# A change to a kernel

A Trainium2 kernel in Tile for eight cores. Each change is traced through the code before it is run; then its result is given, and at the end why.

## The inputs

From the reference program:

~~~python
kernel_name = 'mk_seq_preln_d1_jaxref_r8_e00280'
~~~

The reference program's inputs, by name, type and shape, before any split over the cores:

~~~text
L0_attn_x: bfloat16 [4, 1024, 128]
L0_attn_w_qkv: bfloat16 [128, 384]
L0_attn_b_qkv: bfloat16 [384]
L0_attn_w_out: bfloat16 [128, 128]
L0_attn_b_out: bfloat16 [128]
L0_attn_w1_rpe: bfloat16 [1, 32]
L0_attn_b1_rpe: bfloat16 [32]
L0_attn_w2_rpe: bfloat16 [32, 16]
L0_attn_b2_rpe: bfloat16 [16]
L0_ffn_router_w: bfloat16 [8, 128]
L0_ffn_w_gate: bfloat16 [8, 128, 256]
L0_ffn_w_up: bfloat16 [8, 128, 256]
L0_ffn_w_down: bfloat16 [8, 256, 128]
~~~

## The kernel

This version passes the check below.

~~~python
import contextlib
import numpy as np
import concourse.bass as bass
from concourse import mybir
F32 = mybir.dt.float32
BF16 = mybir.dt.bfloat16
U32 = mybir.dt.uint32
ACT = mybir.ActivationFunctionType
ALU = mybir.AluOpType
ET = mybir.EngineType
H = 16
LMAX = float(np.log1p(1023.0))
POOL_UNITS = (16, 26, 29, 33, 35, 49, 52, 55)
POOL_AV = (19, 29, 33, 36, 38, 53, 56, 59)
TR = 896
NW = 640
def input_shard_spec():
    return {}
def _bf16(a):
    import ml_dtypes
    return np.asarray(a, np.float32).astype(ml_dtypes.bfloat16)
def _consts(nc):
    def grp(off):
        r = np.concatenate([np.arange(NW) + off, np.arange(NW) + 512 + off]).astype(np.float32)
        rel = (np.sign(r) * np.log1p(np.abs(r))).astype(np.float32)
        return np.repeat(rel.reshape(2, 1, NW), 32, axis=1).reshape(64, NW)
    r = np.arange(2048, dtype=np.float32) - 1023
    rels = (np.sign(r) * np.log1p(np.abs(r))).astype(np.float32).reshape(1, 2048)
    relc = np.concatenate([grp(-511), grp(-1023), grp(1)], axis=0)
    hm = np.zeros((128, 16), np.float32)
    for h in range(H):
        hm[8 * h : 8 * h + 8, h] = 1.0 / np.sqrt(8.0)
    pack = np.concatenate(
        [np.eye(128, dtype=np.float32), hm, np.tile(np.arange(8, dtype=np.float32), (128, 1))], axis=1
    )
    z = np.zeros((128, 128))
    return (
        nc.inline_tensor(np.ascontiguousarray(relc), name="relc"),
        nc.inline_tensor(np.ascontiguousarray(pack), name="cpack"),
        nc.inline_tensor(rels, name="rels"),
        nc.inline_tensor(_bf16(np.concatenate([np.eye(128), np.eye(128)[::-1], z, np.eye(128), z], axis=1)), name="identb"),
    )
def _rep(ap, n):
    return bass.AP(ap.tensor, ap.offset, [[0, n]] + [list(d) for d in ap.ap])
def kernel(tc, ins, outs):
    nc = tc.nc
    out = outs[0]
    x = ins["L0_attn_x"]
    xf = x.rearrange("b t c -> (b t) c")
    relc_d, cpack_d, rels_d, identb_d = _consts(nc)
    fr_d = nc.dram_tensor("fr", [16, 2048], F32)
    eg_d = [nc.dram_tensor("eg0", [32, NW], BF16), nc.dram_tensor("eg1", [32, NW], BF16)]
    with contextlib.ExitStack() as es:
        cst = es.enter_context(tc.tile_pool(name="cst", bufs=1))
        wk = es.enter_context(tc.tile_pool(name="wk", bufs=3))
        pp = es.enter_context(tc.tile_pool(name="pp", bufs=16))
        pq = es.enter_context(tc.tile_pool(name="pq", bufs=4))
        ps = es.enter_context(tc.tile_pool(name="ps", bufs=3, space=bass.MemoryType.PSUM))
        pm = es.enter_context(tc.tile_pool(name="pm", bufs=1, space=bass.MemoryType.PSUM))
        po = es.enter_context(tc.tile_pool(name="po", bufs=1, space=bass.MemoryType.PSUM))
        mano = es.enter_context(contextlib.ExitStack())
        mano.enter_context(tc.manual_schedule(engines={ET.DVE, ET.Pool, ET.SP}))
        def psS(dtype=F32):
            return ps.tile([128, 1024 if dtype == F32 else 2048], dtype, tag="S", name="S")
        def psM(dtype=F32):
            return pm.tile([128, 512 if dtype == F32 else 1024], dtype, tag="M", name="M")
        def ct(shape, dtype, name):
            return cst.tile(shape, dtype, name=name)
        relo = ct([64, NW], F32, "relo")
        relt = ct([128, NW], F32, "relt")
        xt = ct([128, 8, 128], BF16, "xt")
        pid = nc.sync.partition_id()
        half = pid % 2
        t0 = pid * 512
        t1 = (pid // 2) * 1024 + (512 - half * 512)
        nc.sync.dma_start(out=xt[:, 0, :], in_=xf[bass.ds(t0, 128), :])
        nc.sync.dma_start(
            out=xt[:, 1:4, :], in_=xf[bass.ds(t0 + 128, 384), :].rearrange("(n p) c -> p n c", p=128)
        )
        nc.sync.dma_start(
            out=xt[:, 4:8, :], in_=xf[bass.ds(t1, 512), :].rearrange("(n p) c -> p n c", p=128)
        )
        nc.sync.dma_start(out=relt[64:128, :], in_=relc_d[bass.ds(half * 64 + 64, 64), :])
        wout = ct([128, 128], BF16, "wout")
        bout = ct([1, 128], BF16, "bout")
        rwb = ct([128, 8], BF16, "rwb")
        nc.sync.dma_start(out=wout[:], in_=ins["L0_attn_w_out"][:, :])
        nc.sync.dma_start(out=bout[:], in_=ins["L0_attn_b_out"].rearrange("(o c) -> o c", o=1))
        nc.sync.dma_start(out=rwb[:], in_=ins["L0_ffn_router_w"].rearrange("e d -> d e"))
        w1c = ct([128, 1], BF16, "w1c")
        b1c = ct([128, 1], BF16, "b1c")
        w2c = ct([128, 16], BF16, "w2c")
        b2c = ct([32, 1], BF16, "b2c")
        wqkv = ct([128, 384], BF16, "wqkv")
        identbj = ct([128, 640], BF16, "identb_s")
        bqk = ct([128, 3], BF16, "bqk")
        nc.scalar.dma_start(out=relo[:], in_=relc_d[0:64, :])
        nc.scalar.dma_start(out=w1c[:], in_=_rep(ins["L0_attn_w1_rpe"].rearrange("o h -> h o"), 4))
        nc.scalar.dma_start(out=b1c[:], in_=_rep(ins["L0_attn_b1_rpe"].rearrange("(h o) -> h o", o=1), 4))
        warm = ct([1, 2], F32, "warm")
        warm2 = ct([1, 2], F32, "warm2")
        nc.vector.memset(warm[:], 0.5)
        nc.scalar.activation(out=warm2[:], in_=warm[:], func=ACT.Exp)
        nc.scalar.dma_start(out=wqkv[:], in_=ins["L0_attn_w_qkv"][:, :])
        nc.scalar.dma_start(out=bqk[:], in_=ins["L0_attn_b_qkv"].rearrange("(k p) -> p k", p=128))
        identb = identbj[:, 0:128]
        identj = identbj[:, 128:256]
        nc.gpsimd.dma_start(out=identbj[:, 0:256], in_=identb_d[:, 0:256])
        nc.gpsimd.dma_start(out=w2c[:], in_=_rep(ins["L0_attn_w2_rpe"][:, :], 4))
        nc.gpsimd.dma_start(out=b2c[:], in_=_rep(ins["L0_attn_b2_rpe"].rearrange("(h o) -> h o", o=1), 2))
        nhalf = ct([128, 8], F32, "nhalf")
        nc.vector.memset(nhalf[:], -0.5)
        inve = ct([128, 2, 2], F32, "inve")
        nc.vector.memset(inve[:], float(np.exp(-1.0)))
        ones1 = ct([1, 128], BF16, "ones1")
        nc.vector.memset(ones1[:], 1.0)
        w2b = ct([128, 2, 16], F32, "w2b")
        nc.vector.memset(w2b[:], 0.0)
        vaug = ct([128, 8, H, 9], BF16, "vaug")
        nc.vector.memset(vaug[:], 1.0)
        w1f = ct([128, 1], F32, "w1f")
        b1f = ct([128, 1], F32, "b1f")
        b2f = ct([32, 1], F32, "b2f")
        w2h = ct([128, 2, 16], BF16, "w2h")
        cpack = ct([128, 152], F32, "cpack_s")
        nc.gpsimd.dma_start(out=cpack[:], in_=cpack_d[:, :])
        warmp = ct([1, 2], F32, "warmp")
        nc.gpsimd.tensor_tensor(out=warmp[:], in0=warm[:], in1=warm[:], op=ALU.pow)
        identf = cpack[:, 0:128]
        hmask = cpack[:, 128:144]
        iota8 = cpack[:, 144:152]
        nc.vector.tensor_copy(out=w1f[:], in_=w1c[:])
        nc.vector.tensor_copy(out=b1f[:], in_=b1c[:])
        def rpe_weights():
            for c in range(4):
                s = slice(32 * c, 32 * c + 32)
                nc.vector.tensor_copy(out=w2b[s, c % 2, :], in_=w2c[s, :])
            nc.vector.tensor_copy(out=b2f[:], in_=b2c[:])
            nc.gpsimd.tensor_copy(out=w2h[:], in_=w2b[:])
        hid = ct([128, NW], F32, "hid")
        egs = [ct([32, NW], BF16, "egs0"), ct([32, NW], BF16, "egs1")]
        tab = [ct([128, H, TR], BF16, "tab0"), ct([128, H, TR], BF16, "tab1")]
        def bias_hid(reg, rel):
            s = slice(64 * reg, 64 * reg + 64)
            nc.scalar.activation(out=hid[s, :], in_=rel, func=ACT.Relu, scale=w1f[s, :], bias=b1f[s, :])
        def bias_mm0(f, a, b):
            for c in range(a, b):
                nc.tensor.matmul(
                    out=f[0:32, 128 * c : 128 * c + 128],
                    lhsT=w2b[0:64].rearrange("p a b -> p (a b)"),
                    rhs=hid[0:64, 128 * c : 128 * c + 128],
                    start=True,
                    stop=True,
                )
        hhi = ct([128, NW], BF16, "hhi")
        hlo = ct([128, NW], BF16, "hlo")
        def bias_split():
            s = slice(64, 128)
            nc.gpsimd.tensor_copy(out=hhi[s, :], in_=hid[s, :])
            nc.gpsimd.tensor_tensor(out=hlo[s, :], in0=hid[s, :], in1=hhi[s, :], op=ALU.subtract)
        def bias_mm_split(a, b):
            s = slice(64, 128)
            f = psM()
            for i, hh in enumerate((hhi, hlo)):
                nc.tensor.matmul(
                    out=f[0:32, 0 : b - a],
                    lhsT=w2h[s].rearrange("p a b -> p (a b)"),
                    rhs=hh[s, a:b],
                    start=(i == 0),
                    stop=(i == 1),
                )
            return f
        def bias_exp(reg, f, a=0, b=NW):
            nc.scalar.activation(out=egs[reg][:, a:b], in_=f[0:32, 0 : b - a], func=ACT.Exp, bias=b2f[:])
        def bias_out(reg):
            (nc.sync, nc.scalar)[reg].dma_start(out=eg_d[reg][:, :], in_=egs[reg][:])
        def table(reg, c0, c1, h0=0, h1=H):
            g = c0 // 512
            src = eg_d[reg][16 * g + h0 : 16 * g + h1, c0 - 512 * g : c1 - 512 * g]
            src = bass.AP(src.tensor, src.offset, [[1, 128]] + [list(d) for d in src.ap])
            nc.sync.dma_start(out=tab[reg][:, h0:h1, c0:c1], in_=src)
        st = ct([128, 8, 6], F32, "st")
        mv = ct([128, 8, 2], F32, "mv")
        ve = ct([128, 8], F32, "ve")
        rstd = ct([128, 8], F32, "rstd")
        xn = ct([128, 8, 128], BF16, "xn")
        xnT = ct([128, 1024], BF16, "xnT")
        def ln_bn(n):
            nc.vector.bn_stats(out=st[:, n, :], in_=xt[:, n, :])
            nc.vector.bn_aggr(out=mv[:, n, :], in_=st[:, n, :])
        def ln_rstd(a, b):
            nc.vector.tensor_scalar(
                out=ve[:, a:b], in0=mv[:, a:b, 1], scalar1=1e-5, scalar2=None, op0=ALU.add
            )
            nc.gpsimd.tensor_tensor(out=rstd[:, a:b], in0=ve[:, a:b], in1=nhalf[:, a:b], op=ALU.pow)
        def ln_apply(a, b):
            for n in range(a, b):
                nc.vector.tensor_scalar(
                    out=xn[:, n, :],
                    in0=xt[:, n, :],
                    scalar1=mv[:, n, 0:1],
                    scalar2=rstd[:, n : n + 1],
                    op0=ALU.subtract,
                    op1=ALU.mult,
                )
        def ln_transpose(a, b):
            tp = psM(BF16)
            for n in range(a, b):
                nc.tensor.transpose(out=tp[:, 128 * (n - a) : 128 * (n - a) + 128], in_=xn[:, n, :], identity=identj)
            return tp
        KT = ct([128, 1024], BF16, "KT")
        qT = ct([128, 512], BF16, "qT")
        qexp = ct([128, H, 4, 128], BF16, "qexp")
        bf = ct([128, 1], F32, "bf")
        gmask = ct([128, 32], F32, "gmask")
        def mm_k(ps_, a, b):
            nc.tensor.matmul(out=ps_, lhsT=wqkv[:, 128:256], rhs=xnT[:, 128 * a : 128 * b], start=True, stop=True)
        def mm_q(ps_, a, b):
            nc.tensor.matmul(out=ps_, lhsT=wqkv[:, 0:128], rhs=xnT[:, 128 * a : 128 * b], start=True, stop=True)
        def mm_v(ps_, a, b):
            for n in range(a, b):
                nc.tensor.matmul(
                    out=ps_[:, 128 * (n - a) : 128 * (n - a) + 128],
                    lhsT=xnT[:, 128 * n : 128 * n + 128],
                    rhs=wqkv[:, 256:384],
                    start=True,
                    stop=True,
                )
        def ev_q(ps_, a, b):
            n = b - a
            nc.scalar.activation(
                out=qT[:, 128 * a : 128 * b].rearrange("p (n c) -> p n c", n=n),
                in_=ps_.rearrange("p (n c) -> p n c", n=n)[:, :, ::-1],
                func=ACT.Identity,
                bias=bf[:],
            )
        def ev_v(ps_, a, b):
            nc.scalar.copy(
                out=vaug[:, a:b, :, 0:8].rearrange("p n h d -> p (n h) d"),
                in_=ps_.rearrange("p (m d) -> p m d", d=8),
            )
        def q_mask(h, a, b, eng=None):
            o_ = qexp[:, h, a:b, :].rearrange("p n c -> p (n c)")
            i_ = qT[:, 128 * a : 128 * b]
            if eng is nc.scalar:
                nc.scalar.activation(out=o_, in_=i_, func=ACT.Copy, scale=hmask[:, h : h + 1])
            else:
                (eng or nc.vector).tensor_scalar(
                    out=o_, in0=i_, scalar1=hmask[:, h : h + 1], scalar2=None, op0=ALU.mult
                )
        O_tiles = {}
        gens, head01 = [], []
        pend_mul, pend_av, pend_pool = [], [], []
        def kb_of(kp_, k):
            return (3, 7)[kp_ // 2] - 2 * (kp_ % 2) - k
        def unit_qk(qt, kp_, k, o):
            S = psS()
            kb = kb_of(kp_, k)
            for i in range(2):
                nc.tensor.matmul(
                    out=S[:, 512 * i : 512 * i + 512],
                    lhsT=KT[:, 128 * kb : 128 * kb + 128],
                    rhs=qexp[:, 8 * o + 4 * i : 8 * o + 4 * i + 4, qt, :],
                    start=True,
                    stop=True,
                )
            return S
        def unit_exp(qt, kp_, k, o, S):
            P = pp.tile([128, 8, 128], BF16, tag="P", name="P")
            nc.scalar.activation(out=P[:], in_=S[:], func=ACT.Exp)
            pend_mul.append(((qt, kp_, k, o), P))
        def do_mul(pool=False):
            key, P = pend_mul.pop(-1 if pool else 0)
            qt, kp_, k, o = key
            c0 = 128 * (qt + 2 * (kp_ % 2) + k)
            (nc.gpsimd if pool else nc.vector).tensor_tensor(
                out=P[:], in0=P[:], in1=tab[kp_ // 2][:, 8 * o : 8 * o + 8, c0 : c0 + 128], op=ALU.mult
            )
            (pend_pool if pool else pend_av).append((key, P))
        av_count = {}
        def do_av(pend=None):
            (qt, kp_, k, o), P2 = (pend or pend_av).pop(0)
            if qt not in O_tiles:
                O_tiles[qt] = po.tile([128, H, 9], F32, tag="O", name="O")
                av_count[qt] = 0
            O = O_tiles[qt]
            for hh in range(8):
                h = 8 * o + hh
                nc.tensor.matmul(
                    out=O[:, h, :],
                    lhsT=P2[:, hh, :],
                    rhs=vaug[:, kb_of(kp_, k), h, :],
                    start=(av_count[qt] == 0 and hh == 0),
                    stop=(av_count[qt] >= 14),
                    skip_group_check=True,
                )
            av_count[qt] += 1
            if av_count[qt] == 16:
                norm(O_tiles.pop(qt), onp[:, qt, :].rearrange("p (h d) -> p h d", h=H))
                if qt % 2:
                    gens.append(head(qt - 1, onp[:, qt - 1 : qt + 1, :], xtb[:, qt - 1 : qt + 1, :], qt == 3))
                    if qt == 1:
                        head01.append(gens[-1])
        onp = ct([128, 4, 128], BF16, "onp")
        x2s = ct([128, 4, 128], F32, "x2s")
        x2h = ct([128, 4, 2, 128], BF16, "x2h")
        xTb = ct([128, 4, 128], BF16, "xTb")
        xg = ct([128, 8, 4, 128], BF16, "xg")
        def norm(O, on):
            rec = wk.tile([128, H], F32, name="rec")
            nc.vector.reciprocal(out=rec[:], in_=O[:, :, 8])
            nc.vector.tensor_tensor(
                out=on,
                in0=O[:, :, 0:8],
                in1=rec[:].rearrange("p (h o) -> p h o", o=1).to_broadcast([128, H, 8]),
                op=ALU.mult,
            )
        def head(q, on, xres, last):
            cp = nc.scalar.copy if last else nc.vector.tensor_copy
            two = lambda ap: ap.rearrange("p (n c) -> p n c", n=2)
            t1 = psM(BF16)
            for j in range(2):
                nc.tensor.transpose(out=t1[:, 128 * j : 128 * j + 128], in_=on[:, j, :], identity=identb)
            yield
            onT = wk.tile([128, 256], BF16, name="onT")
            cp(out=onT[:], in_=t1[:, 0:256])
            yp = psM()
            for j in range(2):
                o_ = yp[:, 128 * j : 128 * j + 128]
                nc.tensor.matmul(out=o_, lhsT=onT[:, 128 * j : 128 * j + 128], rhs=wout[:], start=True, stop=True)
            yield
            x2 = x2s[:, q : q + 2, :]
            nc.vector.tensor_tensor(out=x2, in0=two(yp[:, 0:256]), in1=xres, op=ALU.add)
            st2 = wk.tile([128, 2, 6], F32, name="st2")
            mv2 = wk.tile([128, 2, 2], F32, name="mv2")
            for j in range(2):
                nc.vector.bn_stats(out=st2[:, j, :], in_=x2s[:, q + j, :])
                nc.vector.bn_aggr(out=mv2[:, j, :], in_=st2[:, j, :])
            rs2 = wk.tile([128, 2], F32, name="rs2")
            ve2 = wk.tile([128, 2], F32, name="ve2")
            nc.vector.tensor_scalar(out=ve2[:], in0=mv2[:, :, 1], scalar1=1e-5, scalar2=None, op0=ALU.add)
            nc.gpsimd.tensor_tensor(out=rs2[:], in0=ve2[:], in1=nhalf[:, 0:2], op=ALU.pow)
            yield
            xn2 = wk.tile([128, 2, 128], F32, name="xn2")
            t2 = psM()
            for j in range(2):
                nc.vector.tensor_scalar(
                    out=xn2[:, j, :],
                    in0=x2s[:, q + j, :],
                    scalar1=mv2[:, j, 0:1],
                    scalar2=rs2[:, j : j + 1],
                    op0=ALU.subtract,
                    op1=ALU.mult,
                )
                nc.tensor.transpose(out=t2[:, 128 * j : 128 * j + 128], in_=xn2[:, j, :], identity=identf)
            yield
            xTf = wk.tile([128, 256], F32, name="xTf")
            cp(out=xTf[:], in_=t2[:, 0:256])
            nc.gpsimd.tensor_copy(out=xTb[:, q : q + 2, :], in_=two(xTf[:]))
            lp = psM()
            for j in range(2):
                nc.tensor.matmul(
                    out=lp[:, 8 * j : 8 * j + 8], lhsT=xTf[:, 128 * j : 128 * j + 128], rhs=rwf[:], start=True, stop=True
                )
            yield
            lg = wk.tile([128, 16], F32, name="lg")
            nc.vector.tensor_copy(out=lg[:], in_=lp[:, 0:16])
            mx = wk.tile([128, 2, 8], F32, name="mx")
            ix = wk.tile([128, 2, 8], U32, name="ix")
            for j in range(2):
                nc.vector.max(out=mx[:, j, :], in_=lg[:, 8 * j : 8 * j + 8])
                nc.vector.max_index(out=ix[:, j, :], in_max=mx[:, j, :], in_values=lg[:, 8 * j : 8 * j + 8])
            ex = wk.tile([128, 2, 2], F32, name="ex")
            nc.gpsimd.tensor_tensor(out=ex[:], in0=inve[:], in1=mx[:, :, 0:2], op=ALU.pow)
            ixf = wk.tile([128, 2, 2], F32, name="ixf")
            nc.vector.tensor_copy(out=ixf[:], in_=ix[:, :, 0:2])
            e0 = wk.tile([128, 2, 2, 8], F32, name="e0")
            nc.vector.tensor_tensor(
                out=e0[:].rearrange("p n k e -> p (n k) e"),
                in0=iota8.rearrange("p (o e) -> p o e", o=1).to_broadcast([128, 4, 8]),
                in1=ixf[:].rearrange("p n (k o) -> p (n k) o", o=1).to_broadcast([128, 4, 8]),
                op=ALU.is_equal,
            )
            yield 0
            sg = wk.tile([128, 2, 2], F32, name="sg")
            sm = wk.tile([128, 2, 1], F32, name="sm")
            nc.vector.tensor_scalar(out=sg[:], in0=ex[:], scalar1=1.0, scalar2=None, op0=ALU.add)
            nc.vector.reciprocal(out=sg[:], in_=sg[:])
            nc.vector.scalar_tensor_tensor(
                out=sm[:], in0=sg[:, :, 0:1], scalar=1e-10, in1=sg[:, :, 1:2], op0=ALU.add, op1=ALU.add
            )
            nc.vector.reciprocal(out=sm[:], in_=sm[:])
            nc.vector.tensor_tensor(out=sg[:], in0=sg[:], in1=sm[:].to_broadcast([128, 2, 2]), op=ALU.mult)
            nc.vector.tensor_tensor(
                out=e0[:].rearrange("p n k e -> p (n k) e"),
                in0=e0[:].rearrange("p n k e -> p (n k) e"),
                in1=sg[:].rearrange("p n (k o) -> p (n k) o", o=1).to_broadcast([128, 4, 8]),
                op=ALU.mult,
            )
            ge = wk.tile([128, 2, 8], BF16, name="ge")
            nc.vector.tensor_tensor(out=ge[:], in0=e0[:, :, 0, :], in1=e0[:, :, 1, :], op=ALU.add)
            if last:
                yield 1
            def gates(gb, half_, j):
                for i in range(4):
                    nc.tensor.matmul(
                        out=gb[:, 128 * i : 128 * i + 128],
                        lhsT=ge[:, j, 4 * half_ + i : 4 * half_ + i + 1].to_broadcast([128, 128]),
                        rhs=identb,
                        start=True,
                        stop=True,
                    )
            def gated(gb, half_, j, via=False):
                if via:
                    gs = wk.tile([128, 512], BF16, name="gsb")
                    nc.scalar.copy(out=gs[:], in_=gb[:, 0:512])
                    gb = gs
                nc.vector.tensor_tensor(
                    out=xg[:, 4 * half_ : 4 * half_ + 4, q + j, :],
                    in0=gb[:, 0:512].rearrange("p (e t) -> p e t", e=4),
                    in1=xTb[:, q + j : q + j + 1, :].to_broadcast([128, 4, 128]),
                    op=ALU.mult,
                )
            def residual():
                nc.gpsimd.tensor_copy(out=x2h[:, q : q + 2, 0, :], in_=x2s[:, q : q + 2, :])
                nc.gpsimd.tensor_tensor(
                    out=x2h[:, q : q + 2, 1, :],
                    in0=x2s[:, q : q + 2, :],
                    in1=x2h[:, q : q + 2, 0, :],
                    op=ALU.subtract,
                )
            if last:
                residual()
                gb0, gb1 = psM(), po.tile([128, 512], F32, tag="O", name="gb1")
                gates(gb0, 0, 0)
                gates(gb1, 0, 1)
                yield 2
                gated(gb1, 0, 1, True)
                gated(gb0, 0, 0)
                for j in range(2):
                    gb0 = psM()
                    gates(gb0, 1, j)
                    yield
                    gated(gb0, 1, j, j == 1)
                return
            for half_ in range(2):
                for j in range(2):
                    gb = psM()
                    gates(gb, half_, j)
                    yield
                    gated(gb, half_, j)
            residual()
        def pairs(ap, b):
            return ap.rearrange("p (m b) -> p b m", b=2)[:, b, :]
        u01 = ct([128, 8, 512], BF16, "u01")
        def up(out, q, e):
            for k in range(2):
                nc.tensor.matmul(
                    out=out[:, 256 * k : 256 * k + 256],
                    lhsT=wu[:, e, 128 * k : 128 * k + 128],
                    rhs=xg[:, e, q : q + 2, :].rearrange("p n t -> p (n t)"),
                    start=True,
                    stop=True,
                )
        def ups():
            for e in range(8):
                ub = psM()
                up(ub, 0, e)
                yield
                nc.vector.tensor_copy(out=u01[:, e, :], in_=ub[:])
        def silus(q, i):
            g = psS()
            for jj in range(4):
                nc.tensor.matmul(
                    out=g[:, 256 * jj : 256 * jj + 256],
                    lhsT=wg[:, 2 * i + jj // 2, 128 * (jj % 2) : 128 * (jj % 2) + 128],
                    rhs=xTb[:, q : q + 2, :].rearrange("p n t -> p (n t)"),
                    start=True,
                    stop=True,
                )
            th = pp.tile([128, 2, 512], BF16, tag="P", name="th")
            nc.scalar.activation(out=th[:].rearrange("p a b -> p (a b)"), in_=g[:], func=ACT.Silu)
            return th
        def ffn(q, Y, yout, ths, copies=(), hook=None):
            cnt = [0]
            def acc(lhs, rhs, last):
                for b in range(2):
                    nc.tensor.matmul(
                        out=Y[:, 128 * b : 128 * b + 128],
                        lhsT=pairs(lhs, b),
                        rhs=rhs,
                        start=(cnt[0] == 0),
                        stop=last,
                        skip_group_check=True,
                    )
                    cnt[0] += 1
            for j in range(2):
                for hl in range(2):
                    acc(identbj[:, (384, 256)[j] : (384, 256)[j] + 256], x2h[:, q + j, hl, :], False)
            for e in range(8):
                if q == 0:
                    u = u01[:, e, :]
                else:
                    if e % 2 == 0:
                        ub = psS()
                    u = ub[:, 512 * (e % 2) : 512 * (e % 2) + 512]
                    up(u, q, e)
                    if e in copies:
                        uc = pq.tile([128, 512], BF16, tag="uc", name="uc")
                        nc.scalar.copy(out=uc[:], in_=u)
                        u = uc[:]
                hT = pq.tile([128, 512], BF16, tag="hT", name="hT")
                nc.vector.tensor_tensor(out=hT[:], in0=ths[e // 2][:, e % 2, :], in1=u, op=ALU.mult)
                if hook:
                    hook()
                for k in range(2):
                    acc(hT[:, 256 * k : 256 * k + 256], wd[:, e, k, :], e == 7 and k == 1)
            if q == 0:
                nc.vector.tensor_copy(out=yout, in_=Y[:, 0:256])
            else:
                nc.scalar.copy(out=yout[:, 0:128], in_=Y[:, 0:128])
                nc.vector.tensor_copy(out=yout[:, 128:256], in_=Y[:, 128:256])
        flag = ct([1, 1], U32, "flag")
        safe = ct([128, 4], F32, "safe")
        def guard():
            G = psM()
            for i in range(2):
                nc.gpsimd.tensor_copy(out=gmask[:, 16 * i : 16 * i + 16], in_=hmask)
            for i in range(2):
                w = wqkv[:, 128 * i : 128 * i + 128]
                nc.tensor.matmul(out=G[:, 128 * i : 128 * i + 128], lhsT=w, rhs=w, start=True, stop=True)
            hx = wk.tile([32, 2], F32, name="hx")
            aw2 = wk.tile([32, 16], F32, name="aw2")
            b2a = wk.tile([16, 1], F32, name="b2a")
            one = wk.tile([128, 1], F32, name="one")
            ba = wk.tile([128, 1], F32, name="ba")
            g_ = nc.gpsimd
            g_.memset(safe[:], 1.0)
            g_.memset(one[:], 1.0)
            def absv(out, in_):
                nc.vector.scalar_tensor_tensor(out=out, in0=in_, scalar=-1.0, in1=in_, op0=ALU.mult, op1=ALU.max)
            absv(hx[:, 0:1], w1f[0:32])
            absv(aw2[:], w2b[0:32, 0, :])
            absv(b2a[:], b2f[0:16])
            absv(ba[:], bf[:])
            g_.tensor_scalar(out=hx[:, 0:1], in0=hx[:, 0:1], scalar1=LMAX, scalar2=b1f[0:32], op0=ALU.mult, op1=ALU.add)
            g_.tensor_scalar(out=hx[:, 0:1], in0=hx[:, 0:1], scalar1=0.0, scalar2=None, op0=ALU.max)
            g_.tensor_scalar(out=safe[:, 3:4], in0=ba[:], scalar1=0.5, scalar2=None, op0=ALU.is_le)
            yield
            ga = wk.tile([128, 2, 128], F32, name="ga")
            nc.vector.tensor_tensor(
                out=ga[:].rearrange("p i (h d) -> p (i h) d", d=8),
                in0=G[:, 0:256].rearrange("p (m d) -> p m d", d=8),
                in1=gmask[:].rearrange("p (m o) -> p m o", o=1).to_broadcast([128, 32, 8]),
                op=ALU.mult,
            )
            yield
            gs = wk.tile([128, 2], F32, name="gs")
            nc.vector.tensor_reduce(
                out=gs[:], in_=ga[:], op=ALU.add, axis=mybir.AxisListType.X, apply_absolute_value=True
            )
            g_.tensor_scalar(out=safe[:, 0:2], in0=gs[:], scalar1=float(0.9 / np.sqrt(8.0)), scalar2=None, op0=ALU.is_le)
            F = psM()
            nc.tensor.matmul(out=F[0:16, 0:1], lhsT=aw2[:], rhs=hx[:, 0:1], start=True, stop=True)
            yield
            nc.vector.tensor_scalar(
                out=safe[0:16, 2:3], in0=F[0:16, 0:1], scalar1=b2a[:], scalar2=24.0, op0=ALU.add, op1=ALU.is_le
            )
            C = psM()
            nc.tensor.matmul(out=C[0:1, 0:4], lhsT=one[:], rhs=safe[:], start=True, stop=True)
            yield
            low = wk.tile([1, 4], F32, name="low")
            nc.vector.tensor_scalar(out=low[:], in0=C[0:1, 0:4], scalar1=127.5, scalar2=None, op0=ALU.is_lt)
            nc.vector.tensor_reduce(out=flag[:], in_=low[:], op=ALU.max, axis=mybir.AxisListType.X)
            yield
        def shifted():
            space = [(t[:].rearrange("p h c -> p (h c)")) for t in tab]
            used = [0, 0]
            def ct(shape, dtype, name):
                n = int(np.prod(shape[1:])) * (2 if dtype == F32 else 1)
                i = 0 if used[0] + n <= H * TR else 1
                ap = space[i][0 : shape[0], used[i] : used[i] + n]
                used[i] += n
                ap = ap.bitcast(F32) if dtype == F32 else ap
                return ap if len(shape) == 2 else ap.rearrange("p (a b) -> p a b", a=shape[1])
            relr = ct([32, 2048], F32, "relr")
            fr = ct([16, 2048], F32, "fr_s")
            nc.sync.dma_start(out=relr[:], in_=_rep(rels_d[0, :], 32))
            nc.scalar.activation(out=relr[:], in_=relr[:], func=ACT.Relu, scale=w1f[0:32, :], bias=b1f[0:32, :])
            for i in range(4):
                f = psM()
                c = slice(512 * i, 512 * i + 512)
                nc.tensor.matmul(out=f[0:16, :], lhsT=w2b[0:32, 0, :], rhs=relr[:, c], start=True, stop=True)
                nc.vector.tensor_scalar(out=fr[:, c], in0=f[0:16, :], scalar1=b2f[0:16], scalar2=None, op0=ALU.add)
            nc.sync.dma_start(out=fr_d[:, :], in_=fr[:])
            wf = ct([128, 384], F32, "wf")
            nc.vector.tensor_copy(out=wf[:], in_=wqkv[:])
            xr = ct([128, 1024], F32, "xr")
            kr = ct([128, 1024], F32, "kr")
            qf = ct([128, 1024], F32, "qf")
            xnf = ct([128, 128], F32, "xnf")
            tabh = ct([128, 1920], F32, "tabh")
            qh = ct([128, 128], F32, "qh")
            sb = ct([128, 1024], F32, "sb")
            mx = wk.tile([128, 8], F32, name="mxs")
            nmx = wk.tile([128, 1], F32, name="nmx")
            rc = wk.tile([128, 1], F32, name="rc")
            pb = ct([128, 1024], BF16, "pb")
            pT = ct([128, 1024], BF16, "pT")
            onall = ct([128, 8, 128], BF16, "onall")
            ong = ct([128, 4, 128], BF16, "ong")
            xres = ct([128, 4, 128], BF16, "xres")
            with tc.For_i(0, 4, 1) as b:
                nc.sync.dma_start(out=xt[:], in_=xf[bass.ds(b * 1024, 1024), :].rearrange("(n p) c -> p n c", p=128))
                for n in range(8):
                    ln_bn(n)
                ln_rstd(0, 8)
                for n in range(8):
                    nc.vector.tensor_scalar(
                        out=xnf[:],
                        in0=xt[:, n, :],
                        scalar1=mv[:, n, 0:1],
                        scalar2=rstd[:, n : n + 1],
                        op0=ALU.subtract,
                        op1=ALU.mult,
                    )
                    tp = psM()
                    nc.tensor.transpose(out=tp[:, 0:128], in_=xnf[:], identity=identf)
                    nc.vector.tensor_copy(out=xr[:, 128 * (7 - n) : 128 * (8 - n)], in_=tp[:, 0:128][:, ::-1])
                for i in range(2):
                    qk = psS()
                    for c in range(2):
                        nc.tensor.matmul(
                            out=qk[:, 512 * c : 512 * c + 512],
                            lhsT=wf[:, 128 * i : 128 * i + 128],
                            rhs=xr[:, 512 * c : 512 * c + 512],
                            start=True,
                            stop=True,
                        )
                    if i == 0:
                        nc.scalar.activation(out=qf[:], in_=qk[:][:, ::-1], func=ACT.Identity, bias=bf[:])
                    else:
                        nc.scalar.copy(out=kr[:], in_=qk[:])
                for n in range(8):
                    vp = psM()
                    nc.tensor.matmul(
                        out=vp[:, 0:128], lhsT=xr[:, 128 * n : 128 * n + 128], rhs=wf[:, 256:384], start=True, stop=True
                    )
                    ev_v(vp[:, 0:128], n, n + 1)
                for h in range(H):
                    src = fr_d[h : h + 1, :]
                    nc.sync.dma_start(out=tabh[:], in_=bass.AP(src.tensor, src.offset, [[1, 128], [1, 1920]]))
                    with tc.For_i(0, 8, 1) as qt:
                        nc.vector.tensor_scalar(
                            out=qh[:],
                            in0=qf[:, bass.ds(qt * 128, 128)],
                            scalar1=hmask[:, h : h + 1],
                            scalar2=None,
                            op0=ALU.mult,
                        )
                        S = psS()
                        for c in range(2):
                            c_ = slice(512 * c, 512 * c + 512)
                            nc.tensor.matmul(out=S[:, c_], lhsT=qh[:], rhs=kr[:, c_], start=True, stop=True)
                        nc.vector.tensor_tensor(
                            out=sb[:], in0=S[:], in1=tabh[:, bass.ds(qt * 128, 1024)], op=ALU.add
                        )
                        nc.vector.max(out=mx[:], in_=sb[:])
                        nc.vector.tensor_scalar(out=nmx[:], in0=mx[:, 0:1], scalar1=-1.0, scalar2=None, op0=ALU.mult)
                        nc.scalar.activation(out=pb[:], in_=sb[:], func=ACT.Exp, bias=nmx[:])
                        tp = psM(BF16)
                        for n in range(8):
                            c_ = slice(128 * n, 128 * n + 128)
                            nc.tensor.transpose(out=tp[:, c_], in_=pb[:, c_], identity=identb)
                        nc.vector.tensor_copy(out=pT[:], in_=tp[:])
                        O = po.tile([128, 16], F32, tag="O", name="Os")
                        for n in range(8):
                            nc.tensor.matmul(
                                out=O[:, 0:9],
                                lhsT=pT[:, 128 * n : 128 * n + 128],
                                rhs=vaug[:, n, h, :],
                                start=(n == 0),
                                stop=(n == 7),
                            )
                        nc.vector.reciprocal(out=rc[:], in_=O[:, 8:9])
                        nc.vector.tensor_scalar(
                            out=onall[:, bass.ds(qt, 1), 8 * h : 8 * h + 8].rearrange("p a d -> p (a d)"),
                            in0=O[:, 0:8],
                            scalar1=rc[:],
                            scalar2=None,
                            op0=ALU.mult,
                        )
                with tc.For_i(0, 2, 1) as g:
                    row = b * 1024 + g * 512
                    nc.sync.dma_start(
                        out=xres[:], in_=xf[bass.ds(row, 512), :].rearrange("(n p) c -> p n c", p=128)
                    )
                    nc.vector.tensor_copy(out=ong[:], in_=onall[:, bass.ds(g * 4, 4), :])
                    with_bias(xtb, xres)
                    for q in (0, 2):
                        for _ in head(q, ong[:, q : q + 2, :], xtb[:, q : q + 2, :], False):
                            pass
                    for q, y in ((0, y01), (2, y23)):
                        Y = po.tile([128, 256], F32, tag="O", name="Y")
                        if q == 0:
                            for _ in ups():
                                pass
                        ffn(q, Y, y[:], [silus(q, i) for i in range(4)])
                        o1 = out.rearrange("b t c -> (b t) c")
                        nc.sync.dma_start(
                            out=o1[bass.ds(row + 128 * q, 256), :].rearrange("(t k) c -> t (k c)", k=2), in_=y[:]
                        )
        with tc.manual_schedule(engines={ET.PE}):
            bias_hid(0, relo[:])
            ln_bn(0)
            ln_rstd(0, 1)
            rpe_weights()
            f0 = psS()
            ln_apply(0, 1)
            tpa = ln_transpose(0, 1)
            ln_bn(1)
            nc.vector.tensor_copy(out=xnT[:, 0:128], in_=tpa[:, 0:128])
            qa = psM()
            mm_q(qa[:, 0:128], 0, 1)
            mm_k(qa[:, 128:256], 0, 1)
            mm_v(qa[:, 256:384], 0, 1)
            bias_mm0(f0, 0, 5)
            nc.gpsimd.tensor_copy(out=bf[:], in_=bqk[:, 0:1])
            ln_bn(2)
            ln_bn(3)
            ln_rstd(1, 4)
            ev_q(qa[:, 0:128], 0, 1)
            nc.scalar.copy(out=KT[:, 0:128], in_=qa[:, 128:256])
            bias_hid(1, relt[64:128, :])
            bias_split()
            for h in range(8):
                q_mask(h, 0, 1, nc.scalar if h >= 5 else None)
            ev_v(qa[:, 256:384], 0, 1)
            bias_exp(0, f0)
            bias_out(0)
            table(0, 256, 512, 0, 8)
            table(0, 0, 256, 0, 8)
            table(0, 256, 512, 8, 16)
            table(0, 0, 256, 8, 16)
        u_order = [(0, 1, 1, 0), (0, 1, 1, 1), (0, 1, 0, 0), (0, 1, 0, 1)]
        u_order += [(0, 0, k, o) for k in (1, 0) for o in range(2)]
        for qt in range(4):
            for kp_ in range(4):
                for o in range(2):
                    for k in (0, 1):
                        if (qt, kp_, k, o) not in u_order:
                            u_order.append((qt, kp_, k, o))
        wg = ct([128, 8, 256], BF16, "wg")
        wu = ct([128, 8, 256], BF16, "wu")
        wd = ct([128, 8, 2, 128], BF16, "wd")
        brow = ct([1, 128], F32, "brow")
        brow2 = ct([1, 2, 128], BF16, "brow2")
        browb = ct([128, 128], F32, "browb")
        xtb = ct([128, 4, 128], F32, "xtb")
        def with_bias(out, in_):
            for n in range(4):
                nc.gpsimd.tensor_tensor(out=out[:, n, :], in0=in_[:, n, :], in1=browb[:], op=ALU.add)
        rwf = ct([128, 8], F32, "rwf")
        def prologue_rest():
            for h in range(8, 16):
                q_mask(h, 0, 1, nc.scalar if h >= 14 else None)
            ln_apply(1, 4)
            tpb = ln_transpose(1, 4)
            ln_bn(4)
            nc.vector.tensor_copy(out=xnT[:, 128:512], in_=tpb[:, 0:384])
            kb_ = psM()
            mm_k(kb_[:, 0:384], 1, 4)
            ln_bn(5)
            nc.vector.tensor_copy(out=KT[:, 128:512], in_=kb_[:, 0:384])
            yield
            f1 = bias_mm_split(0, 512)
            bias_exp(1, f1, 0, 512)
            f2 = bias_mm_split(512, NW)
            bias_exp(1, f2, 512, NW)
            bias_out(1)
            ln_bn(6)
            ln_bn(7)
            ln_rstd(4, 8)
            yield
            vb = psM()
            mm_v(vb[:, 0:384], 1, 4)
            ev_v(vb[:, 0:384], 1, 4)
            ln_apply(4, 8)
            yield
            tpc = ln_transpose(4, 8)
            nc.vector.tensor_copy(out=xnT[:, 512:1024], in_=tpc[:, 0:512])
            kc = psM()
            mm_k(kc[:], 4, 8)
            nc.vector.tensor_copy(out=KT[:, 512:1024], in_=kc[:])
            yield
            qb = psM()
            mm_q(qb[:, 0:384], 1, 4)
            ev_q(qb[:, 0:384], 1, 4)
            for h in range(16):
                q_mask(h, 1, 2, nc.gpsimd if h < 10 else None)
            yield
            vc = psM()
            mm_v(vc[:], 4, 8)
            ev_v(vc[:], 4, 8)
            table(1, 0, 256)
            table(1, 256, 512)
            for r in range(2):
                table(r, 512, 640)
            nc.sync.dma_start(out=identbj[:, 256:640], in_=identb_d[:, 256:640])
            nc.sync.dma_start(out=wg[:], in_=ins["L0_ffn_w_gate"].rearrange("e d h -> d e h"))
            nc.sync.dma_start(out=wu[:], in_=ins["L0_ffn_w_up"].rearrange("e d h -> d e h"))
            nc.sync.dma_start(out=wd[:], in_=ins["L0_ffn_w_down"].rearrange("e (k p) d -> p e k d", p=128))
            for r in range(2):
                table(r, 640, 768)
            for r in range(2):
                table(r, 768, 896)
            yield
            yield
            br = psM()
            nc.tensor.matmul(out=br[0:1, 0:128], lhsT=bqk[:, 2:3], rhs=wout[:], start=True, stop=False)
            nc.tensor.matmul(out=br[0:1, 0:128], lhsT=ones1[:, 0:1], rhs=bout[:], start=False, stop=True)
            nc.vector.tensor_copy(out=brow[:], in_=br[0:1, 0:128])
            nc.vector.tensor_copy(out=brow2[:, 0, :], in_=brow[:])
            nc.vector.tensor_tensor(out=brow2[:, 1, :], in0=brow[:], in1=brow2[:, 0, :], op=ALU.subtract)
            yield
            br = psM()
            for j in range(2):
                nc.tensor.matmul(out=br[:, 0:128], lhsT=ones1[:], rhs=brow2[:, j, :], start=(j == 0), stop=(j == 1))
            nc.vector.tensor_copy(out=browb[:], in_=br[:, 0:128])
            with_bias(xtb, xt[:, 0:4, :])
            nc.vector.tensor_copy(out=rwf[:], in_=rwb[:])
            yield
            yield from guard()
            for h in range(0, 16, 2):
                q_mask(h, 2, 4, nc.gpsimd)
                yield
                q_mask(h + 1, 2, 4)
        y01 = ct([128, 256], BF16, "y01")
        y23 = ct([128, 256], BF16, "y23")
        def step():
            for g_ in list(gens):
                if next(g_, 1) == 1:
                    gens.remove(g_)
                    if g_ is head01[0]:
                        gens.append(ups())
        N = len(u_order)
        pro = prologue_rest()
        S_q = {0: unit_qk(*u_order[0])}
        acto = contextlib.ExitStack()
        for n in range(N):
            if n == 16:
                acto.enter_context(tc.manual_schedule(engines={ET.Activation}))
            next(pro, None)
            unit_exp(*u_order[n], S_q.pop(n))
            for m in (n + 1, n + 2):
                if m < N and m not in S_q and (m == n + 1 or n >= 99):
                    S_q[m] = unit_qk(*u_order[m])
            if n in POOL_UNITS:
                do_mul(True)
            if pend_pool and n in POOL_AV:
                do_av(pend_pool)
            if n >= 4:
                for i in range(2):
                    if len(pend_mul) > 1:
                        do_mul()
                        if len(pend_av) > 1:
                            do_av()
            step()
        while pend_mul:
            do_mul()
        while pend_av:
            do_av()
        acto.close()
        mano.close()
        last = gens.pop()
        e01 = ct([128, 8, 256], BF16, "e01")
        e23 = ct([128, 8, 256], BF16, "e23")
        op = out.rearrange("b t c -> (b t c)").rearrange("(r t c) -> t r c", r=8, c=256)
        Y = po.tile([128, 256], F32, tag="O", name="Y")
        while next(last) != 1:
            pass
        ffn(0, Y, y01[:], [silus(0, i) for i in range(4)])
        ths = [silus(2, i) for i in range(4)]
        with tc.collective(replica_groups=[list(range(8))], shared_outs=[e01[:], e23[:]], sems=2) as cc:
            pat = "R p f -> S p R f"
            inc = cc.remote_dma_broadcast_einops(e01[:], y01[:], remote_sem=cc.sems[0], repeat=pat)
            while next(last) != 2:
                pass
            Y3 = po.tile([128, 256], F32, tag="O", name="Y")
            next(last)
            ffn(2, Y3, y23[:], ths, (1, 3, 5), lambda: next(last, None))
            cc.wait_inc(cc.sems[0], inc, acquire=[e01[:]])
            nc.sync.dma_start(out=op[0:128], in_=e01[:])
            cc.remote_dma_broadcast_einops(e23[:], y23[:], remote_sem=cc.sems[1], repeat=pat)
            cc.wait_inc(cc.sems[1], inc, acquire=[e23[:]])
        nc.sync.dma_start(out=op[128:256], in_=e23[:])
        fv = nc.values_load(flag[0:1, 0:1], min_val=0, max_val=1)
        with tc.If(fv > 0):
            shifted()
~~~

## The check

Each version is built for the chip and then run in the instruction-level simulator with its race detector on. The run must end, and the outputs must be finite and agree with the reference within bounds. A version can fail by a data race, a semaphore race, a deadlock, NaN or inf, wrong values, a read of memory that it has not written, or a refusal by the build. The simulator fills memory that was never written with NaN and refuses most reads of bytes that still belong to an earlier tile. Tile gives a tile its slot at its first write; tiles of one tag take their slots in the order in which the code first writes them, while other ready work may be reordered; a deadlock over slots is found when the kernel is built.

## Change 1, to the kernel above

~~~diff
--- before.py
+++ after.py
@@ -9,9 +9,10 @@
 ALU = mybir.AluOpType
 ET = mybir.EngineType
 H = 16
+KEPT = 8
 LMAX = float(np.log1p(1023.0))
-POOL_UNITS = (16, 26, 29, 33, 35, 49, 52, 55)
-POOL_AV = (19, 29, 33, 36, 38, 53, 56, 59)
+POOL_UNITS = (16, 26, 29, 33, 35, 48, 50, 52, 54, 56)
+POOL_AV = (19, 29, 33, 36, 38, 52, 54, 56, 58, 60)
 TR = 896
 NW = 640
 def input_shard_spec():
@@ -463,7 +464,7 @@
                     stop=True,
                 )
         def ups():
-            for e in range(8):
+            for e in range(KEPT):
                 ub = psM()
                 up(ub, 0, e)
                 yield
@@ -497,24 +498,34 @@
             for j in range(2):
                 for hl in range(2):
                     acc(identbj[:, (384, 256)[j] : (384, 256)[j] + 256], x2h[:, q + j, hl, :], False)
+            ubs = {}
+            def ahead(n):
+                for e in range(8):
+                    if (q == 0 and e < KEPT) or e in ubs or len(ubs) >= n:
+                        continue
+                    i = len(ubs)
+                    if i % 2 == 0:
+                        slot[0] = psS()
+                    ubs[e] = slot[0][:, 512 * (i % 2) : 512 * (i % 2) + 512]
+                    up(ubs[e], q, e)
+            slot = [None]
+            hTs = []
             for e in range(8):
-                if q == 0:
-                    u = u01[:, e, :]
-                else:
-                    if e % 2 == 0:
-                        ub = psS()
-                    u = ub[:, 512 * (e % 2) : 512 * (e % 2) + 512]
-                    up(u, q, e)
-                    if e in copies:
-                        uc = pq.tile([128, 512], BF16, tag="uc", name="uc")
-                        nc.scalar.copy(out=uc[:], in_=u)
-                        u = uc[:]
+                ahead(len([i for i in ubs if i < e]) + 4)
+                u = ubs[e] if e in ubs else u01[:, e, :]
+                if e in copies:
+                    uc = pq.tile([128, 512], BF16, tag="uc", name="uc")
+                    nc.scalar.copy(out=uc[:], in_=u)
+                    u = uc[:]
                 hT = pq.tile([128, 512], BF16, tag="hT", name="hT")
                 nc.vector.tensor_tensor(out=hT[:], in0=ths[e // 2][:, e % 2, :], in1=u, op=ALU.mult)
-                if hook:
+                if hook and e == 0:
                     hook()
-                for k in range(2):
-                    acc(hT[:, 256 * k : 256 * k + 256], wd[:, e, k, :], e == 7 and k == 1)
+                    hook()
+                hTs.append(hT)
+                for i in ([e - 1] if e else []) + ([7] if e == 7 else []):
+                    for k in range(2):
+                        acc(hTs[i][:, 256 * k : 256 * k + 256], wd[:, i, k, :], i == 7 and k == 1)
             if q == 0:
                 nc.vector.tensor_copy(out=yout, in_=Y[:, 0:256])
             else:
~~~

### Trace

1. The diff, hunk by hunk.
- Constants: `KEPT = 8`. `POOL_UNITS` and `POOL_AV` grow from 8 to 10 entries, and only the tail from 48 on differs. This touches pool tag "P" (16 slots), the "O" PSUM slot (1), and Pool and DVE order.
- `ups`: `range(8)` becomes `range(KEPT)`, touching `u01` and tag "M".
- `ffn`: up-projections go through `ahead`, up to four beyond the current expert, into tag "S" (3 slots of 2 banks). `hook` is called twice at e == 0. Each expert's down matmuls but the last one's run one trip later from `hTs` (tag "hT", 4 slots).

2. `ups`. `KEPT` is 8, so the trips and the eight writes of `u01` are unchanged. In `ahead` with q == 0, `(q == 0 and e < KEPT)` holds for all e, so `ubs` stays empty and `u01[:, e, :]` is read as before. Closed.

3. Pool unit pairing. `do_mul(True)` pops the newest pending unit, which is unit n, because `unit_exp` has just appended it. `do_av(pend_pool)` pops the oldest.
- 16 goes at 19, 26 at 29, 29 at 33, 33 at 36, 35 at 38.
- At 52 the list is [48, 50, 52] and 48 leaves. At 54, 50 leaves; at 56, 52; at 58, 54; at 60, 56.
- The list ends empty, and N is 64, so index 60 is reached. No unit is lost.

4. Does the first qt = 3 product open a new "O" tile before qt = 2 has had its sixteen? `po` has one slot, and `O_tiles[3]` written in the code before the last write and read of `O_tiles[2]` would have to wait for them. The queue by hand:
- n = 4: mul 0, mul 1, av 0. n = 5: mul 2, av 1, mul 3, av 2. n = 6: mul 4, av 3, mul 5, av 4. n = 7: mul 6, av 5. From then on, up to the first Pool trip at n = 16, trip n does mul n-1 and av n-2.
- At a Pool trip `pend_mul` falls back to one entry, so nothing is multiplied on DVE and `pend_av` keeps its one entry.
- End of n = 47: pend_mul [47], pend_av [46].
- n = 48: Pool takes 48; pend_mul [47].
- n = 49: mul 47, av 46; pend_mul [49], pend_av [47].
- n = 50: Pool takes 50; pend_mul [49]; av 47 is still outstanding.
- n = 51: mul 49, av 47. Units 32 to 47 are then all counted (33 at n = 36, 35 at n = 38), so `av_count[2]` is 16 and `norm` is emitted.
- n = 52: Pool takes 52, then av 48 opens `O_tiles[3]`.
The first write of the new tile follows the last accessor of the old one by one trip. Had the entry been 51 instead of 52, or had one more Pool trip come in between, the order would have reversed; as printed it holds. Closed by the n = 51 trip.

5. The earlier boundaries. qt 0 ends with av 15 at n = 18, and 16 follows at 19. qt 1 ends with av 31 at n = 34 (29 went at 33), and 33 follows at 36. These entries are not altered.

6. The end of the loop. n = 53: mul 51, av 49. n = 55: mul 53, av 51. n = 57: mul 55, av 53. n = 58: pool av 54, mul 57, av 55. The tail drains 63. qt 3 gets 5 Pool and 11 DVE units, 16 in all, so the last `head` is appended once, in the final `while pend_av`. The head for q = 0 starts at n = 34 and takes 11 calls, ending at n = 44; `ups` takes 9 calls, n = 45 to 53. `gens.pop()` therefore finds the last head alone.

7. "P" slots. `exp` of unit 63 needs the slot of unit 47, whose product is emitted at n = 51. The first `th` tiles need units 48 to 51, emitted by n = 54. No slot waits on a later instruction.

8. Do the early ups of `ffn(2)` read `xg` before it is written? `up` reads `xg[:, e, 2:4, :]`.
- Before the call, the explicit `next(last)` after yield 2 emits `gated(gb1, 0, 1, True)` and `gated(gb0, 0, 0)`, so experts 0 to 3 are complete for both blocks. It also emits the first half-1 `gates`.
- e = 0: `ahead(0 + 4)` emits ups 0, 1, 2, 3 only. Then hook one emits `gated(gb0, 1, 0)` and the gates for j = 1, and hook two emits `gated(gb0, 1, 1, True)` and returns. Experts 4 to 7 are now written.
- e = 1: `ahead(5)` emits up 4, after both hooks.
- e = 2: up 5. e = 3: up 6. e = 4: `ahead(8)` emits up 7. Later trips emit none.
Two hooks suffice, because the generator has one yield left and then its end; `next(last, None)` absorbs the rest. Closed by the bound of 4.

9. "S" slots in that loop. Tiles: (0,1), (2,3), (4,5), (6,7), which is four over three slots. The fourth is first written at e = 3 by up 6. The readers of (0,1) are the product of e = 0 and the `nc.scalar.copy` of e = 1, both emitted earlier and neither depending on up 6. Each half is 512 fp32, one bank, so ups into one half and reads of the other stay on different banks, which the Trainium skill's PSUM page permits. `slot` is bound before `ahead` is first called.

10. Delayed down matmuls. e = 0 emits none; e = 1 emits 0; e = 6 emits 5; e = 7 emits 6 then 7. `stop` falls on i == 7, k == 1. `cnt` starts at 0 with the identity terms, so only the first matmul has `start`. By the PSUM page that clears the bank's bits and later first writes overwrite, so the sum is the same. At most two `hT` tiles wait at once and four slots exist; hT 4 needs acc 0, emitted at e = 1.

11. "O" and "M" around it. Y3's first write comes after `gated(gb1…)` has been emitted, since `next(last)` precedes `ffn`. The "M" tile of the second half-1 gates comes after `gated(gb0, 1, 0)` in the same hook. No cycle.

12. Legality and `shifted()`. The additional Pool products have SBUF operands only. In `shifted()`, no hook is passed and the heads have run to their end, so `xg` is complete before `ahead`; `ups()` has filled `u01`.

13. Weighing. The riskiest accesses are the "O" slot at n = 52, closed by av 47 and `norm` at n = 51, and up 4 reading `xg`, closed by the two hooks at e == 0. No fault was found, so the forecast is a pass.

Verdict before the run: it passes the check (chance of passing: 93 in 100).

### Result

The version passed the check.

## Why change 1 passed

A near version read memory that it had not written, or went out of bounds:

~~~text
concourse.bass_interp.WorkerFailure: Worker process crashed during simulation: 2 (exit code 1), 7 (exit code 1)
Worker 2 raised RuntimeError: Attempt to read data for sbuf tensor xg_193 (id: 54) accessed memory that's partially uninitialized
(The other workers' errors are in this exception's `raised`, and on stderr.)
~~~

From that version to this one:

~~~diff
--- before.py
+++ after.py
@@ -12,6 +12,6 @@
 KEPT = 8
 LMAX = float(np.log1p(1023.0))
-POOL_UNITS = (16, 26, 29, 33, 35, 49, 52, 55)
-POOL_AV = (19, 29, 33, 36, 38, 53, 56, 59)
+POOL_UNITS = (16, 26, 29, 33, 35, 48, 50, 52, 54, 56)
+POOL_AV = (19, 29, 33, 36, 38, 52, 54, 56, 58, 60)
 TR = 896
 NW = 640
@@ -520,5 +520,6 @@
                 hT = pq.tile([128, 512], BF16, tag="hT", name="hT")
                 nc.vector.tensor_tensor(out=hT[:], in0=ths[e // 2][:, e % 2, :], in1=u, op=ALU.mult)
-                if hook:
+                if hook and e == 0:
+                    hook()
                     hook()
                 hTs.append(hT)
~~~

The easiest place to break is `up` running ahead in `ffn(2, ...)`. `up` reads `xg[:, e, q : q + 2, :]`, here blocks 2 and 3. For experts 4 to 7 those blocks are written only inside `hook`: one call emits `gated(gb0, 1, 0)` for block 2, the next emits `gated(gb0, 1, 1, True)` for block 3.

At e = 0 `ahead` stops at four, so only experts 0 to 3 are read. Both were finished by the `next(last)` before the call. The two `hook()` lines under `if hook and e == 0:` then write experts 4 to 7, and up 4 is emitted at e = 1.

The near version called `hook` once per expert. Up 4 at e = 1 was emitted after one call: block 2 written, block 3 not. That fits "partially uninitialized" on `xg_193`; the message does not name the instruction, but `up` is the only reader of `xg` in the code, and in the near version only up 4 was emitted before a write of its slice. The Pool lists, which also differ, write no part of `xg`. The rule, that a read must follow the write in the order the code emits, comes from the code and the message.

The original kernel was protected because `up(u, q, e)` was emitted in its own trip: up 4 came after four hooks.

The new Pool lists hold too: av 47 goes out at n = 51, and av 48 opens the next "O" tile at n = 52.

On a chip. No chip run of this version is shown, and a pass in the simulator leaves that open.

The trace in hindsight. The forecast was right. Step 8 decided it: it ran the two hooks against the bound of four and found up 4 after both.

Step 7 is false in "units 48 to 51, emitted by n = 54": 48 goes out at n = 52, 49 at 53, 50 at 54 and 51 at 55, as step 6 itself has for 51. Its conclusion stands, since n = 55 still precedes the `silus` calls after the loop. Step 1 is false in "up to four beyond the current expert": `ahead` keeps four up-projections counting the current one, so it reaches three beyond it, as step 8 has with up 4 at e = 1.

The pass settles the doubts over the "O" slot in step 4, the "S" slots in step 9 and the delayed down matmuls in step 10 for the simulator. Step 4's variant with 51 in place of 52 was not run.

To carry over. When matmuls are issued several experts ahead inside a loop whose hook emits the writes of their operand, count how many hook calls precede the first read of each slice, and check that the last block is written by then.
